# A change to a kernel

A Trainium2 kernel in raw Bass. Each change is traced through the code before it is run; then its result is given, and at the end why.

## The inputs

From the reference program:

~~~python
kernel_name = 'mk_cond_resid_d4_seqx_r4_aa3ea5'
~~~

The reference program's inputs, by name, type and shape:

~~~text
x: float32 [32, 256, 256]
fside_BxSxS_0: float32 [32, 256, 256]
itok_B_18_1004: int32 [32]
itok_B_0_8: int32 [32]
itok_B_0_7: int32 [32]
itok_B_0_2: int32 [32]
L0_cond_Wq: float32 [256, 256]
L0_cond_bq: float32 [256]
L0_cond_Wk: float32 [256, 256]
L0_cond_bk: float32 [256]
L0_cond_Wv: float32 [256, 256]
L0_cond_bv: float32 [256]
L0_cond_Wo: float32 [256, 256]
L0_cond_bo: float32 [256]
L0_cond_b_prev: float32 [1, 1, 256]
L0_cond_b_self: float32 [1, 1, 256]
L1_cond_W1: float32 [10, 256, 64]
L1_cond_b1: float32 [10, 64]
L1_cond_W2: float32 [10, 64, 256]
L1_cond_b2: float32 [10, 256]
L1_cond_gamma: float32 [10, 256]
L1_cond_beta: float32 [10, 256]
L2_cond_weight: float32 [8, 256, 256]
L2_cond_bias: float32 [8, 256]
L3_cond_W1: float32 [256, 64]
L3_cond_b1: float32 [64]
L3_cond_v: float32 [64]
~~~

## The kernel

This version passes the check below. Parts that the changes do not touch are left out, as marked.

~~~python
from contextlib import ExitStack
import numpy as np
import concourse.bass as bass
from concourse import mybir
F32 = mybir.dt.float32
F32R = mybir.dt.float32r
I32 = mybir.dt.int32
ALU = mybir.AluOpType
ACT = mybir.ActivationFunctionType
AX = mybir.AxisListType
B, S, D = 32, 256, 256
H, DH = 16, 16
P = 128
NC2 = D // P
PAIRS = H // 2
PH = PAIRS // 2
A1 = 64
LANG, SUBJ, KINDS = 10, 8, 3
VW = 32
NX = D + A1
NEG = -1e30
EPS = 1e-5
SCALE = 1.0 / 4.0
UNITS = 16
SPLIT = ((0, 0), (0, 1), (1, 0))
SK = 16 * (2 * (3 + 3) + 1)
FIRST, LAST = 6, 28
PIECES = [
# ... lines 29 to 34 left out
NAMES = [n for _, n, _, _ in PIECES]
def done(b, per=1, nth=None):
    nth = per if nth is None else nth
    if isinstance(b, int):
        return 0 if b < 0 else B * per if b >= B else b * per + nth
    return b * per + nth
def loaded(b, par):
    return max(0, 8 * (b - par) + 16) if isinstance(b, int) else 8 * (b - par) + 16
def before(b, unit):
    if isinstance(b, int):
        return max(0, min(b, B) * UNITS + unit) if b < B else B * UNITS
    return b * UNITS + unit
def block4(nc: bass.Bass, x, xT, sT, lens, lang, subj, kind, wq, bq, wk, bk, wv, bv, wo, bo, bprev,
# ... lines 48 to 50 left out
    with ctx:
        def sb(name, shape, dt=F32):
            return ctx.enter_context(nc.sbuf_tensor(name, shape, dt))
        def pb(name):
            return ctx.enter_context(nc.psum_tensor(name, [P, 512], F32))
        sems = {}
        def sem(name):
            if name not in sems:
                sems[name] = ctx.enter_context(nc.semaphore(name))
            return sems[name]
        qst = [sb(f"qst{i}", [P, PAIRS, 2 * S], F32R) for i in range(2)]
        kst = [sb(f"kst{i}", [P, PAIRS, S], F32R) for i in range(2)]
        xin = [sb(f"xin{i}", [P, NC2, S]) for i in range(2)]
        sin = [sb(f"sin{i}", [P, NC2, S]) for i in range(2)]
# ... lines 65 to 84 left out
        rec = sb("rec", [P, 2, H])
# ... lines 86 to 130 left out
        W = {n: [sb(f"W{n}{r}", [P, NC2, D], F32R) for r in range(2)] for n in ("q", "k", "v", "o")}
# ... lines 132 to 142 left out
        lwn = [flat[:, 2048 + 512 * i:2560 + 512 * i].rearrange("p (c n) -> p c n", c=NC2) for i in range(2)]
        lcat = [flat[:, 3072 + 320 * 2 * i:3072 + 320 * 2 * (i + 1)].rearrange("p (c n) -> p c n", c=NC2)
                for i in range(1)] + [x3[:, :, :]]
        eye2 = y
        w3s = x1b2[:, 0, 0:2 * A1].rearrange("p (c n) -> p c n", c=NC2)
# ... lines 148 to 150 left out
        btab = tv[0][0:SUBJ, :, :].rearrange("p a b -> p (a b)")[:, 0:NX]
# ... lines 152 to 157 left out
        SN = [pb(f"SN{i}") for i in range(2)]
        ST = [pb(f"ST{i}") for i in range(2)]
        PV = pb("PV")
        M = [pb(f"M{i}") for i in range(3)]
        bank = {n: M[k] for _, n, _, k in PIECES if k < 3} | {"q": PV, "x2T": PV}
        lws_d = nc.dram_tensor("lws", [SUBJ, P, 2 * NC2 * NX], F32, kind="Internal").ap()
        lbs_d = nc.dram_tensor("lbs", [SUBJ, NX], F32, kind="Internal").ap()
        mrow_d = nc.dram_tensor("mrows", [B, S], F32, kind="Internal").ap()
        lwst = [lwp[:, :, :, :], kst[1][:, :, :].rearrange("p a n -> p (a n)")[:, 0:2 * NC2 * NX].rearrange(
            "p (r c n) -> p r c n", r=2, c=NC2)]
        xT3, sT3 = (a.rearrange("b (c p) n -> b p c n", p=P) for a in (xT, sT))
        x4, o4 = (a.rearrange("b (c p) n -> b p c n", p=P) for a in (x, out))
        w1v = w1.rearrange("l (c p) n -> l p c n", p=P)
        pm3 = pmask_d.rearrange("k (c p) n -> k p c n", p=P)
        ld_w = sem("ld_w")
        ld_l = [sem("ld_l0"), sem("ld_l1")]
        set_dve = sem("set_dve")
        set_pe = sem("set_pe")
        set_act = sem("set_act")
        fold = sem("fold")
        cat = sem("cat")
        eyed = sem("eyed")
        lsplit = sem("lsplit")
        lsaved = sem("lsaved")
        saved = sem("saved")
        ready = sem("ready")
        block = ctx.enter_context(nc.Block())
        WL = 19
        def at_work(t):
            if not isinstance(t, int):
                return dict.fromkeys("ABCEFG", True)
            return {n: 0 <= t + o < B for n, o in zip("ABCEFG", (2, 1, 0, -1, -2, -3))}
        def steps(eng, step):
            for t in range(-2, FIRST):
                step(t, t % 2)
            with eng.Fori(FIRST, LAST, 2) as t:
                step(t, 0)
                step(t + 1, 1)
            for t in range(LAST, B + 3):
                step(t, t % 2)
        def tokens(a):
            return a.rearrange("(c p) n -> p c n", p=P)
        @block.sync
        def _(sp):
# ... lines 202 to 207 left out
            assert len(loads) == WL
            with nc.allow_non_contiguous_dma(reason="small constants"):
                for dst, src in loads:
                    sp.dma_start(dst, src).then_inc(ld_w, 16)
            sp.dma_start(idx[:, 0, :], lang).then_inc(sem("ld_i"), 16)
            sp.dma_start(idx[:, 1, :], subj).then_inc(sem("ld_i"), 16)
            sp.dma_start(idx[:, 2, :], kind).then_inc(sem("ld_i"), 16)
            for i in range(2):
                sp.dma_start(v3r[:, i, :], v3.to_broadcast([P, A1])).then_inc(sem("ld_v3"), 16)
            sp.wait_ge(sem("mask_split"), 1)
            sp.dma_start(mrow_d, mrows.bitcast(F32)).then_inc(saved, 16)
            sp.wait_ge(sem("btab"), 1)
            sp.dma_start(lbs_d, btab).then_inc(saved, 16)
            for i in range(2):
                sp.dma_start(lcat[i][:, :, 0:D], tokens(lwT[i])).then_inc(ld_l[i], 16)
                sp.dma_start(lwn[i], tokens(lw[i])).then_inc(ld_l[i], 16)
            for j in range(SUBJ):
                i = j % 2
                sp.wait_ge(lsplit, j + 1)
                sp.dma_start(lws_d[j], lwst[i].rearrange("p a b n -> p (a b n)").bitcast(F32)).then_inc(lsaved, 16)
                if j + 2 < SUBJ:
                    sp.wait_ge(fold, j + 1)
                    sp.dma_start(lcat[i][:, :, 0:D], tokens(lwT[j + 2])).then_inc(ld_l[i], 16)
                    sp.dma_start(lwn[i], tokens(lw[j + 2])).then_inc(ld_l[i], 16)
            sp.wait_ge(saved, 32)
            sp.wait_ge(lsaved, 16 * SUBJ)
            sp.wait_ge(sem("ld_i"), 48)
            def which(k, b, most):
                return sp.value_load(idx[0:1, k, bass.ds(b, 1)], min_val=0, max_val=most)
            def stack_q(half, b, par):
                at, pairs = slice(64 * half, 64 * half + 64), slice(PH * half, PH * half + PH)
                sp.wait_ge(saved, 32)
                sp.wait_ge(sem("qsplit"), done(b))
                sp.wait_ge(sem("st_ready"), done(b - 2, UNITS, UNITS // 2 * (1 + half)))
                for e in range(2):
                    for r in range(3):
                        row = 48 * e + 16 * r
                        sp.dma_start(qst[par][row:row + 16, pairs, e * S:e * S + S].bitcast(F32),
                                     qp[r % 2][at, e, :].bitcast(F32)).then_inc(sem(f"stack{half}"), 16)
                sp.dma_start(kst[par][96:97, pairs, :].bitcast(F32),
                             mrow_d[bass.ds(b, 1), :].unsqueeze(1).to_broadcast([1, PH, S])).then_inc(
                                 sem(f"stack{half}"), 16)
            def stack_k(half, b, par):
                at, pairs = slice(64 * half, 64 * half + 64), slice(PH * half, PH * half + PH)
                sp.wait_ge(saved, 32)
                sp.wait_ge(sem("ksplit"), done(b))
                for e in range(2):
                    for r in range(3):
                        row = 48 * e + 16 * r
                        sp.dma_start(kst[par][row:row + 16, pairs, :].bitcast(F32),
                                     kp[r // 2][at, e, :].bitcast(F32)).then_inc(sem(f"stack{half}"), 16)
            def step(t, par):
                on = at_work(t)
                odd = 1 - par
                if on["B"]:
                    stack_q(1, t + 1, odd)
                    stack_k(1, t + 1, odd)
                if on["C"]:
                    sp.wait_ge(saved, 32)
                    sp.wait_ge(sem("mrow1"), done(t))
                    sp.dma_start(qst[par][97:98, PH:PAIRS, :].bitcast(F32), mrow[:, :, :].bitcast(F32)).then_inc(sem("mput1"), 16)
                if not isinstance(t, int) or 0 <= t + 3 < B or t == -2:
                    for b, i in ([(0, 0), (1, 1)] if isinstance(t, int) and t == -2 else [(t + 3, odd)]):
                        sp.wait_ge(saved, 32)
                        sp.wait_ge(sem("xsplit"), done(b - 2))
                        sp.wait_ge(sem("ssplit"), done(b - 2))
                        sp.dma_start(xin[i][:], xT3[b]).then_inc(sem(f"ld_x{i}"), 16)
                        sp.dma_start(sin[i][:], sT3[b]).then_inc(sem(f"ld_s{i}"), 16)
                if on["E"]:
                    la = which(0, t - 1, LANG - 1)
                    sp.wait_ge(saved, 32)
                    sp.wait_ge(sem("wsplit"), done(t - 2))
                    sp.dma_start(w1raw[:], w1v[la]).then_inc(sem("ld_w12"), 16)
                    sp.dma_start(w2raw[:], w2[la].unsqueeze(0).to_broadcast([2, A1, D])).then_inc(sem("ld_w12"), 16)
                    sp.wait_ge(sem("hlo"), done(t - 2))
                    with nc.allow_non_contiguous_dma(reason="a bias a partition"):
                        sp.dma_start(b1c[:], b1[la].unsqueeze(0).to_broadcast([2, A1, 1])).then_inc(sem("ld_b1"), 16)
                if on["F"]:
                    su = which(1, t - 2, SUBJ - 1)
                    sp.wait_ge(saved, 32)
                    sp.wait_ge(sem("lin"), done(t - 3, 2))
                    sp.dma_start(lwp[:].rearrange("p a b n -> p (a b n)").bitcast(F32), lws_d[su]).then_inc(sem("ld_lw"), 16)
                    sp.wait_ge(sem("x3"), done(t - 3, 2))
                    sp.dma_start(lbr[:], lbs_d[bass.ds(su, 1), :].to_broadcast([P, NX])).then_inc(sem("ld_lb"), 16)
                if on["F"]:
                    ki = which(2, t - 2, KINDS - 1)
                    sp.wait_ge(saved, 32)
                    sp.wait_ge(sem("masked"), done(t - 3))
                    sp.wait_ge(sem("r3"), done(t - 3))
# ... lines 297 to 299 left out
                if on["B"]:
                    sp.wait_ge(saved, 32)
                    sp.wait_ge(sem("mrow0"), done(t + 1))
                    sp.dma_start(qst[odd][97:98, 0:PH, :].bitcast(F32), mrow[:, :, :].bitcast(F32)).then_inc(sem("mput0"), 16)
                if on["A"]:
                    stack_k(0, t + 2, par)
                if on["F"]:
                    sp.wait_ge(saved, 32)
                    sp.wait_ge(sem("gained"), done(t - 2))
                if on["E"]:
                    sp.dma_start(gar[:], gamma[bass.ds(la, 1), :].to_broadcast([P, D])).then_inc(sem("ld_ga"), 16)
                if on["G"]:
                    sp.wait_ge(saved, 32)
                    sp.wait_ge(sem("outs"), done(t - 3, 2))
                    sp.dma_start(o4[t - 3], ob[odd][:]).then_inc(sem(f"stored{odd}"), 16)
                if on["C"]:
                    lb_ = which(0, t, LANG - 1)
                    sp.wait_ge(saved, 32)
                    sp.wait_ge(sem("x1"), done(t - 1))
                    sp.dma_start(xr[:], x4[t]).then_inc(sem("ld_xr"), 16)
                    sp.wait_ge(sem("x1sum"), done(t - 1))
                    sp.dma_start(b2r[:], b2[bass.ds(lb_, 1), :].to_broadcast([P, D])).then_inc(sem("ld_b"), 16)
                    sp.dma_start(ber[:], beta[bass.ds(lb_, 1), :].to_broadcast([P, D])).then_inc(sem("ld_b"), 16)
            steps(sp, step)
            for i in range(2):
                sp.wait_ge(sem(f"stored{i}"), 16 * B // 2)
        @block.tensor
        def _(pe):
            def three(dst, left, right):
                n = 0
                for c in range(NC2):
                    for a, b in SPLIT:
                        last = nc.tensor.matmul(dst, left(a, c), right(b, c), start=n == 0, stop=n == 5)
                        n += 1
                return last
            def turn(dst, src):
                for c in range(NC2):
                    for i in range(2):
                        last = nc.tensor.transpose(dst[:, c * S + i * P:c * S + i * P + P],
                                                   src[:, i, c * P:c * P + P], ident[:])
                return last
            pe.wait_ge(ld_w, 16 * WL)
            for n, w, col in ((0, "q", 4), (2, "k", 6), (4, "k", 4)):
                for e in range(2):
                    for c in range(NC2):
                        nc.tensor.matmul(M[0][:, n + e:n + e + 1], raw[w][:, c, e * P:e * P + P],
                                         bcol[:, col + c:col + c + 1], start=c == 0, stop=c == 1)
            pe.wait_ge(set_dve, 2)
            for c in range(NC2):
                nc.tensor.matmul(M[1][:, 0:D], bvb[:, c, :], raw["o"][:, c, :], start=c == 0, stop=c == 1)
            for c in range(NC2):
                last = nc.tensor.matmul(M[2][0:SUBJ, 0:A1], lbTs[:, c, 0:SUBJ], w3s[:, c, :],
                                        start=c == 0, stop=c == 1)
            last.then_inc(set_pe, 1)
            for j in range(SUBJ):
                i = j % 2
                pe.wait_ge(eyed, j + 1)
                if j >= 2:
                    pe.wait_ge(lsplit, j - 1)
                for hc in range(NC2):
                    for oc in range(NC2):
                        last = nc.tensor.matmul(SN[i][:, hc * A1:hc * A1 + A1], lwn[i][:, oc, hc * P:hc * P + P],
                                                w3s[:, oc, :], start=oc == 0, stop=oc == 1)
                last.then_inc(fold, 1)
            pe.wait_ge(ready, 1)
            READER = {"q": ("qf", 1, 1), "k": ("kf", 1, 1), "ks": ("prod", 1, 1), "v": ("v", 1, 1),
                      "vs": ("vself", 1, 1), "ss": ("nself", 1, 1), "m0": ("mrow0", 1, 1),
                      "m1": ("mrow1", 1, 1), "num0": ("nv", 2, 1), "num1": ("nv", 2, 2),
                      "aT": ("aTlo", 1, 1), "wo": ("x1", 1, 1), "x1T": ("x1Tlo", 1, 1), "h": ("hlo", 1, 1),
                      "ad": ("y", 1, 1), "x2T": ("x2Tlo", 1, 1), "lin0": ("x3", 2, 1), "lin1": ("x3", 2, 2),
                      "srep": ("masked", 1, 1), "pT": ("p3T", 1, 1), "pool": ("outs", 2, 2),
                      "pv0": ("pvt", 2, 1), "pv1": ("pvt", 2, 2)}
            def step(t, par):
                on = at_work(t)
                odd = 1 - par
# ... lines 375 to 390 left out
                def group(g, b, i):
# ... lines 392 to 398 left out
                    for kb in range(2):
                        for j in range(4):
                            last = nc.tensor.matmul(PV[32 * j:32 * j + 32, (g % 2) * S:(g % 2) * S + S],
                                                    vaug[i][:, kb, 4 * g + j, :], pt[:, g % 2, kb, j, :],
                                                    start=kb == 0, stop=kb == 1)
                    last.then_inc(sem("pv_done"), 1)
                def unit(s):
                    pair, half = s // 2, s % 2
                    if on["C"]:
                        if s == 0 or s == UNITS // 2:
                            pe.wait_ge(sem(f"mput{s // 8}"), done(t, 16))
                        pe.wait_ge(sem("exp_done"), before(t, s - 1) if s else before(t - 1, UNITS - 1))
                        nc.tensor.matmul(ST[s % 2][:], kst[par][0:98, pair, half * P:half * P + P],
                                         qst[par][0:98, pair, :], start=True, stop=True).then_inc(sem("st_ready"), 1)
                    if on["B"]:
                        if s == 0 or s == UNITS // 2:
                            pe.wait_ge(sem(f"stack{s // 8}"), done(t + 1, SK))
                        pe.wait_ge(sem("maxed"), before(t + 1, s - 1) if s else before(t, UNITS - 1))
                        for e in range(2):
                            last = nc.tensor.matmul(SN[s % 2][:, e * S:e * S + S],
                                                    qst[odd][0:97, pair, e * S + half * P:e * S + half * P + P],
                                                    kst[odd][0:97, pair, :], start=True, stop=True)
                        last.then_inc(sem("sn_ready"), 1)
                def rows_of_maxima(half, b, i):
                    free(f"m{half}")
                    pe.wait_ge(sem(f"mneg{half}"), done(b))
                    for c in range(2):
                        last = nc.tensor.transpose(bank[f"m{half}"][0:8, c * P:c * P + P],
                                                   mneg[i][:, c, 8 * half:8 * half + 8].bitcast(F32), ident[:])
                    last.then_inc(sem(f"m{half}_pe"), 1)
                def project(name, w, src):
                    for e in range(2):
                        last = three(bank[name][:, e * S:e * S + S], lambda r, c: w[r][:, c, e * P:e * P + P],
                                     lambda r, c: src[r][:, c, :])
                    last.then_inc(sem(f"{name}_pe"), 1)
                def values(name, left, w):
                    for i in range(2):
                        last = three(bank[name][:, i * D:i * D + D], lambda r, c: left[r][:, c, i * P:i * P + P],
                                     lambda r, c: w[r][:, c, :])
                    last.then_inc(sem(f"{name}_pe"), 1)
                def queries_back(i):
                    free(f"num{i}")
                    pe.wait_ge(sem("pvt"), done(t - 1, 2))
                    for g in range(4):
                        last = nc.tensor.transpose(bank[f"num{i}"][:, g * P:g * P + P],
                                                   pvt[:, g, i * P:i * P + P], ident[:])
                    last.then_inc(sem("num_pe"), 1)
                def linear(i):
                    free(f"lin{i}")
                    pe.wait_ge(sem("x2Thi"), done(t - 2))
                    pe.wait_ge(sem("x2Tlo"), done(t - 2))
                    pe.wait_ge(sem("ld_lw"), done(t - 2, 16))
                    three(bank[f"lin{i}"][:, 0:NX], lambda r, c: x2T[r][:, c, i * P:i * P + P],
                          lambda r, c: lwp[:, r, c, :]).then_inc(sem("lin"), 1)
# ... lines 453 to 474 left out
                    pe.wait_ge(sem("ssplit"), done(t + 2))
# ... lines 476 to 491 left out
                if on["F"]:
# ... lines 493 to 495 left out
                    for i in range(2):
                        for r in range(2):
                            last = nc.tensor.matmul(bank["ad"][:, i * D:i * D + D], hst[:, i * P:i * P + P],
                                                    w2p[r][:], start=r == 0, stop=r == 1)
                    last.then_inc(sem("ad_pe"), 1)
                unit(6)
                if on["A"]:
                    free("k")
                    pe.wait_ge(sem("xhi"), done(t + 2))
                    pe.wait_ge(sem("xsplit"), done(t + 2))
                    project("k", W["k"], xs[par])
                unit(7)
# ... lines 508 to 512 left out
                if on["B"]:
# ... lines 514 to 516 left out
                    for i in range(2):
                        n = 0
                        for e in range(2):
                            for r in range(2):
# ... lines 521 to 523 left out
                                n += 1
                    last.then_inc(sem("ss_pe"), 1)
                if on["B"]:
                    free("v")
# ... lines 528 to 536 left out
                if on["G"]:
                    free("pool")
                    pe.wait_ge(sem("p3T"), done(t - 3))
                    for i in range(2):
                        for c in range(2):
                            last = nc.tensor.matmul(bank["pool"][:, i * D:i * D + D], p3T[:, c, i * P:i * P + P],
                                                    x3[:, c, 0:D], start=c == 0, stop=c == 1)
                    last.then_inc(sem("pool_pe"), 1)
                if on["B"]:
                    rows_of_maxima(0, t + 1, odd)
# ... lines 547 to 564 left out
                if on["F"]:
                    linear(0)
                if on["E"]:
                    free("x1T")
                    pe.wait_ge(sem("x1"), done(t - 1))
                    turn(bank["x1T"], x1).then_inc(sem("x1T_pe"), 1)
                unit(15)
                if on["F"]:
                    linear(1)
            steps(pe, step)
        @block.gpsimd
        def _(pool):
            nc.gpsimd.memset(mhalf[:], -0.5).then_inc(sem("pool_set"), 1)
            pool.wait_ge(sem("pool_set"), 1)
            pool.wait_ge(ready, 1)
            def hi(dst, src):
                pool.sem_inc(sem("waited_pool"), 1)
                return nc.gpsimd.tensor_scalar(dst, src, 1.0, 0.0, ALU.mult, ALU.add)
            def lo(dst, src, high):
                return nc.gpsimd.tensor_tensor(dst, src, high.bitcast(F32), ALU.subtract)
            def step(t, par):
                on = at_work(t)
                if on["A"]:
                    pool.wait_ge(sem("shi"), done(t + 2))
                    pool.wait_ge(sem("vs_pe"), done(t))
                    lo(ss[par][1][:], sin[par][:], ss[par][0][:]).then_inc(sem("ssplit"), 1)
                if on["C"]:
                    pool.wait_ge(sem("eself"), done(t))
# ... lines 593 to 604 left out
                if on["A"]:
                    pool.wait_ge(sem("xhi"), done(t + 2))
                    pool.wait_ge(sem("v_pe"), done(t))
                    lo(xs[par][1][:], xin[par][:], xs[par][0][:]).then_inc(sem("xsplit"), 1)
                if on["E"]:
                    pool.wait_ge(sem("nv"), done(t - 1, 2))
                    pool.wait_ge(sem("rec"), done(t - 1, 2))
                    nc.gpsimd.tensor_tensor(att[:].rearrange("p c (h d) -> p c h d", d=DH),
                                            nv[:].rearrange("p c (h d) -> p c h d", d=DH),
# ... lines 614 to 622 left out
                if on["F"]:
                    pool.wait_ge(sem("var"), done(t - 2))
                    pool.wait_ge(sem("normed"), done(t - 3))
                    pool.sem_inc(sem("waited_pool"), 1)
                    nc.gpsimd.tensor_scalar(veps[:], mv[:, :, 1], 1.0, EPS, ALU.mult, ALU.add).then_inc(sem("veps"), 1)
                    pool.wait_ge(sem("veps"), done(t - 2))
                    nc.gpsimd.tensor_tensor(rstd[:], veps[:], mhalf[:], ALU.pow).then_inc(sem("rstd"), 1)
                if on["A"]:
                    pool.wait_ge(sem("kf"), done(t + 2))
# ... lines 632 to 640 left out
                if on["E"]:
                    pool.wait_ge(sem("ld_xr"), done(t - 1, 16))
                    nc.gpsimd.tensor_tensor(xb[:], xr[:], bop[:].unsqueeze(1).to_broadcast([P, 2, D]),
                                            ALU.add).then_inc(sem("xb"), 1)
                    pool.wait_ge(sem("ld_w12"), done(t - 1, 32))
                    pool.wait_ge(sem("h_pe"), done(t - 2))
# ... lines 647 to 652 left out
                    lo(w2p[1][:], w2raw[:], w2p[0][:]).then_inc(sem("wsplit"), 1)
                    pool.wait_ge(sem("x1"), done(t - 1))
                    pool.wait_ge(sem("ld_b"), done(t - 1, 32))
                    pool.wait_ge(sem("y"), done(t - 2))
                    nc.gpsimd.tensor_tensor(x1b2[:], x1[:], b2r[:].unsqueeze(1).to_broadcast([P, 2, D]),
                                            ALU.add).then_inc(sem("x1b2"), 1)
                    pool.wait_ge(sem("x2"), done(t - 2))
                    nc.gpsimd.tensor_tensor(x1be[:], x1[:], ber[:].unsqueeze(1).to_broadcast([P, 2, D]),
                                            ALU.add).then_inc(sem("x1sum"), 1)
            steps(pool, step)
        @block.scalar
        def _(act):
            def copy(dst, src, bias=0.0):
                return nc.scalar.activation(dst, src, ACT.Identity, bias=bias)
            act.wait_ge(ready, 1)
            def halves(name):
                return bank[name][:].rearrange("p (c q) -> p c q", c=2)
            def step(t, par):
                on = at_work(t)
                odd = 1 - par
                def unit(s):
                    if not on["C"]:
                        return
                    g, kb = s // 4, s % 2
                    act.wait_ge(sem("st_ready"), before(t, s + 1))
                    if s % 4 == 0:
                        act.wait_ge(sem("pv_done"), max(0, 4 * t + g - 1) if isinstance(t, int) else 4 * t + g - 1)
                    nc.scalar.activation(pt[:, g % 2, kb, 2 * (s // 2 % 2):2 * (s // 2 % 2) + 2, :],
                                         ST[s % 2][:].rearrange("p (h q) -> p h q", h=2), ACT.Exp,
                                         scale=SCALE).then_inc(sem("exp_done"), 1)
                def groups(b, k):
                    act.wait_ge(sem("pv_done"), done(b, 4, 2 * k + 2))
                    act.wait_ge(sem("num_pe"), done(b - 1, 2))
                    copy(pvt[:, 2 * k:2 * k + 2, :], PV[:].rearrange("p (g q) -> p g q", g=2)).then_inc(sem("pvt"), 1)
                unit(0)
                if on["A"]:
                    act.wait_ge(sem(f"ld_s{par}"), loaded(t + 2, par))
                    act.wait_ge(sem("vs_pe"), done(t))
                    copy(ss[par][0][:], sin[par][:]).then_inc(sem("shi"), 1)
                if on["C"]:
                    act.wait_ge(sem("m1_pe"), done(t))
                    act.wait_ge(sem("mput0"), done(t, 16))
                    copy(mrow[:], bank["m1"][0:PAIRS, 0:S].rearrange("p (c q) -> p c q", c=2)).then_inc(sem("mrow1"), 1)
                    act.wait_ge(sem("earg"), done(t))
                    act.wait_ge(sem("tv"), done(t - 2))
# ... lines 698 to 702 left out
                if on["G"]:
                    act.wait_ge(sem("x3"), done(t - 3, 2))
                    act.wait_ge(sem("tvv"), done(t - 4))
                    nc.scalar.activation(th[:], x3[:, :, D:NX], ACT.Tanh).then_inc(sem("tanh"), 1)
                unit(2)
                if on["F"]:
# ... lines 709 to 712 left out
                if on["A"]:
                    act.wait_ge(sem(f"ld_x{par}"), loaded(t + 2, par))
                    act.wait_ge(sem("v_pe"), done(t))
                    copy(xs[par][0][:], xin[par][:]).then_inc(sem("xhi"), 1)
                unit(3)
                if on["A"]:
# ... lines 719 to 721 left out
                    for e in range(2):
                        copy(qf[:, e, :], bank["q"][:, e * S:e * S + S], bqc[:, e:e + 1]).then_inc(sem("qe" if e == 0 else "qf"), 1)
                unit(4)
                unit(5)
# ... lines 726 to 734 left out
                if on["A"]:
                    act.wait_ge(sem("k_pe"), done(t + 2))
                    act.wait_ge(sem("ksplit"), done(t + 1))
                    for e in range(2):
                        copy(kf[:, e, :], bank["k"][:, e * S:e * S + S], bkc[:, e:e + 1]).then_inc(sem("ke" if e == 0 else "kf"), 1)
                unit(8)
                if on["G"]:
                    act.wait_ge(sem("pT_pe"), done(t - 3))
                    act.wait_ge(sem("pool_pe"), done(t - 4))
                    copy(p3T[:], halves("pT")).then_inc(sem("p3T"), 1)
                unit(9)
                if on["B"]:
# ... lines 747 to 750 left out
                if on["E"]:
                    act.wait_ge(sem("aT_pe"), done(t - 1))
                    act.wait_ge(sem("wo_pe"), done(t - 2))
                    copy(aT[0][:], halves("aT")).then_inc(sem("aThi"), 1)
                unit(10)
                if on["C"]:
                    groups(t, 0)
                unit(11)
                if on["F"]:
                    act.wait_ge(sem("x2T_pe"), done(t - 2))
                    act.wait_ge(sem("lin"), done(t - 3, 2))
                    copy(x2T[0][:], halves("x2T")).then_inc(sem("x2Thi"), 1)
                if on["B"]:
                    act.wait_ge(sem("m0_pe"), done(t + 1))
                    act.wait_ge(sem("mput1"), done(t, 16))
                    copy(mrow[:], bank["m0"][0:PAIRS, 0:S].rearrange("p (c q) -> p c q", c=2)).then_inc(sem("mrow0"), 1)
                unit(12)
                unit(13)
                if on["B"]:
                    act.wait_ge(sem("vs_pe"), done(t + 1))
                    act.wait_ge(sem("tv"), done(t))
                    copy(vself[:], halves("vs")).then_inc(sem("vself"), 1)
                unit(14)
                unit(15)
                if on["E"]:
                    act.wait_ge(sem("x1T_pe"), done(t - 1))
                    act.wait_ge(sem("h_pe"), done(t - 2))
                    copy(x1T[0][:], halves("x1T")).then_inc(sem("x1Thi"), 1)
            steps(act, step)
        @block.vector
        def _(dve):
            def wide(n):
                return bank[n][:].rearrange("p (c q) -> p c q", c=2)
            link = sem("set_dve_order")
            n_link = [0]
            def after(ins):
                n_link[0] += 1
                ins.then_inc(link, 1)
                dve.wait_ge(link, n_link[0])
            for i in range(2):
                nc.vector.memset(qst[i][0:96].bitcast(F32), 0.0).then_inc(link, 1)
                nc.vector.memset(qst[i][96:98].bitcast(F32), 1.0).then_inc(link, 1)
                nc.vector.memset(vaug[i][:, :, :, DH + 1:VW], 0.0).then_inc(link, 1)
                nc.vector.memset(vaug[i][:, :, :, DH:DH + 1], 1.0).then_inc(link, 1)
            n_link[0] += 8
            dve.wait_ge(link, n_link[0])
            dve.wait_ge(ld_w, 16 * WL)
            after(nc.vector.tensor_copy(lenf[:], leni[:]))
            nc.vector.tensor_scalar(mrows, kid, lenf[:, 0:1], NEG, ALU.is_ge, ALU.mult).then_inc(sem("mask_split"), 1)
            for n in ("q", "k", "v", "o"):
# ... lines 801 to 803 left out
            for c in range(NC2):
                nc.vector.tensor_copy(bvb[:, c, :], bcol[:, 8 + c:9 + c].to_broadcast([P, P])).then_inc(set_dve, 1)
            dve.wait_ge(set_pe, 1)
            bias = M[0]
            after(nc.vector.tensor_tensor(bqc[:], bias[:, 0:2], bcol[:, 0:2], ALU.add))
            after(nc.vector.tensor_tensor(bkc[:], bias[:, 2:4], bcol[:, 2:4], ALU.add))
            after(nc.vector.tensor_tensor(bsc[:], bias[:, 4:6], bcol[:, 2:4], ALU.add))
            after(nc.vector.tensor_tensor(bop[:], M[1][:, 0:D], bos, ALU.add))
            nc.vector.tensor_tensor(btab[:, D:NX], M[2][0:SUBJ, 0:A1], b3s, ALU.add).then_inc(sem("btab"), 1)
            for j in range(SUBJ):
                i = j % 2
                dve.wait_ge(ld_l[i], 32 * (j // 2 + 1))
                nc.vector.tensor_tensor(lwn[i], lwn[i], eye2[:], ALU.add).then_inc(eyed, 1)
                after(nc.vector.tensor_tensor(lcat[i][:, :, 0:D], lcat[i][:, :, 0:D], eye2[:], ALU.add))
                dve.wait_ge(fold, j + 1)
                after(nc.vector.tensor_copy(lcat[i][:, :, D:NX],
                                            SN[i][:, 0:2 * A1].rearrange("p (c n) -> p c n", c=NC2)))
                if j >= 2:
                    dve.wait_ge(lsaved, 16 * (j - 1))
                after(nc.vector.tensor_copy(lwst[i][:, 0], lcat[i]))
                nc.vector.tensor_tensor(lwst[i][:, 1], lcat[i], lwst[i][:, 0].bitcast(F32),
                                        ALU.subtract).then_inc(lsplit, 1)
            dve.wait_ge(lsplit, SUBJ)
            dve.wait_ge(lsaved, 16 * SUBJ)
            dve.wait_ge(saved, 32)
            for i in range(2):
                after(nc.vector.memset(kst[i][96:98].bitcast(F32), 1.0))
            nc.vector.memset(rec[:], 0.0).then_inc(ready, 1)
            dve.wait_ge(sem("ld_v3"), 32)
            def step(t, par):
                on = at_work(t)
                odd = 1 - par
                def maxima(half, b, i):
                    hs = slice(8 * half, 8 * half + 8)
                    dve.wait_ge(sem("nself"), done(b))
                    dve.wait_ge(sem("maxed"), before(b, 8 * half + 8))
                    dve.wait_ge(sem(f"m{half}_pe"), done(b - 2))
                    return nc.vector.scalar_tensor_tensor(out=mneg[i][:, :, hs], in0=mx[i][:, :, hs], scalar=-1.0,
                                                          in1=nself[i][:, :, hs], op0=ALU.mult, op1=ALU.min)
                def unit(s):
                    if not on["B"]:
                        return
                    dve.wait_ge(sem("sn_ready"), before(t + 1, s + 1))
                    if s < 2:
                        dve.wait_ge(sem("earg"), done(t - 1))
                    nc.vector.tensor_reduce(out=mx[odd][:, s % 2, 2 * (s // 2):2 * (s // 2) + 2],
                                            in_=SN[s % 2][:].rearrange("p (h k) -> p h k", h=2),
                                            op=ALU.max, axis=AX.X).then_inc(sem("maxed"), 1)
                def low(dst, name, high):
                    return nc.vector.tensor_tensor(dst[:], wide(name), high[:].bitcast(F32), ALU.subtract)
                def numerators(i):
# ... lines 855 to 859 left out
                    nc.vector.tensor_tensor(tot[:, i, :], v4[:, :, DH], eself[odd][:, i, :],
                                            ALU.add).then_inc(sem("tot"), 1)
                    nc.vector.tensor_tensor(nv[:, i, :].rearrange("p (h d) -> p h d", d=DH), v4[:, :, 0:DH],
                                            tv[odd][:, i, :].rearrange("p (h d) -> p h d", d=DH),
                                            ALU.add).then_inc(sem("nv"), 1)
                    dve.wait_ge(sem("tot"), done(t - 1, 2, i + 1))
                    nc.vector.reciprocal(rec[:, i, :], tot[:, i, :]).then_inc(sem("rec"), 1)
                def third(i, b):
                    dve.wait_ge(sem("lin"), done(b, 2, i + 1))
                    dve.wait_ge(sem("ld_lb"), done(b, 16))
                    dve.wait_ge(sem("tanh"), done(b - 1))
                    dve.wait_ge(sem("pool_pe"), done(b - 1))
                    dve.wait_ge(sem("outs"), done(b - 1, 2))
                    nc.vector.tensor_tensor(x3[:, i, :], bank[f"lin{i}"][:, 0:NX], lbr[:],
                                            ALU.add).then_inc(sem("x3"), 1)
                if on["C"]:
                    maxima(1, t, par).then_inc(sem("mneg1"), 1)
# ... lines 877 to 885 left out
                if on["B"]:
# ... lines 887 to 890 left out
                    for e in range(2):
                        nc.vector.scalar_tensor_tensor(out=pr[:, e, :], in0=bank["ks"][:, e * S:e * S + S],
                                                       scalar=bsc[:, e:e + 1], in1=qf[:, e, :], op0=ALU.add,
                                                       op1=ALU.mult).then_inc(sem("pr0" if e == 0 else "prod"), 1)
                unit(2)
                if on["G"]:
# ... lines 897 to 900 left out
                    dve.wait_ge(sem("srep_pe"), done(t - 4))
                    nc.vector.tensor_reduce(out=sc[:], in_=tvv[:], op=ALU.add, axis=AX.X).then_inc(sem("sc"), 1)
                unit(3)
                if on["F"]:
# ... lines 905 to 1006 left out
def kernel(**a):
    import concourse.bacc as bacc
    from concourse.bass_utils import run_bass_kernel_spmd
    def c(v):
        return np.ascontiguousarray(v)
# ... lines 1012 to 1020 left out
    data = {
# ... lines 1022 to 1037 left out
        "kidx": np.tile(np.arange(S, dtype=np.float32), (B, 1)), "pmask": pmask,
    }
    nc = bacc.Bacc("TRN2", target_bir_lowering=False, num_devices=1)
    aps = [nc.dram_tensor(f"in_{n}", v.shape, mybir.dt.from_np(v.dtype), kind="ExternalInput").ap()
           for n, v in data.items()]
    o = nc.dram_tensor("out_0", (B, S, D), F32, kind="ExternalOutput").ap()
    by = dict(zip(data, aps))
# ... lines 1045 to 1051 left out
~~~

## The check

Each version is built for the chip and then run in the instruction-level simulator with its race detector on. The run must end, and the outputs must be finite and agree with the reference within bounds. A version can fail by a data race, a semaphore race, a deadlock, NaN or inf, wrong values, a read of memory that it has not written, or a refusal by the build. The simulator fills memory that was never written with NaN and refuses most reads of bytes that still belong to an earlier tile.

## Change 1, to the kernel above

~~~diff
--- before.py
+++ after.py
@@ -177,10 +177,13 @@
         fold = sem("fold")
         cat = sem("cat")
         eyed = sem("eyed")
+        eyec = sem("eyec")
+        lhi = sem("lhi")
         lsplit = sem("lsplit")
         lsaved = sem("lsaved")
         saved = sem("saved")
         ready = sem("ready")
+        tables = sem("tables")
         block = ctx.enter_context(nc.Block())
         WL = 19
         def at_work(t):
@@ -188,7 +191,9 @@
                 return dict.fromkeys("ABCEFG", True)
             return {n: 0 <= t + o < B for n, o in zip("ABCEFG", (2, 1, 0, -1, -2, -3))}
         def steps(eng, step):
-            for t in range(-2, FIRST):
+            step(-1, 1)
+            eng.wait_ge(tables, 1)
+            for t in range(0, FIRST):
                 step(t, t % 2)
             with eng.Fori(FIRST, LAST, 2) as t:
                 step(t, 0)
@@ -214,24 +219,13 @@
             sp.dma_start(idx[:, 2, :], kind).then_inc(sem("ld_i"), 16)
             for i in range(2):
                 sp.dma_start(v3r[:, i, :], v3.to_broadcast([P, A1])).then_inc(sem("ld_v3"), 16)
+            for b in range(2):
+                sp.dma_start(xin[b][:], xT3[b]).then_inc(sem(f"ld_x{b}"), 16)
+                sp.dma_start(sin[b][:], sT3[b]).then_inc(sem(f"ld_s{b}"), 16)
             sp.wait_ge(sem("mask_split"), 1)
             sp.dma_start(mrow_d, mrows.bitcast(F32)).then_inc(saved, 16)
             sp.wait_ge(sem("btab"), 1)
             sp.dma_start(lbs_d, btab).then_inc(saved, 16)
-            for i in range(2):
-                sp.dma_start(lcat[i][:, :, 0:D], tokens(lwT[i])).then_inc(ld_l[i], 16)
-                sp.dma_start(lwn[i], tokens(lw[i])).then_inc(ld_l[i], 16)
-            for j in range(SUBJ):
-                i = j % 2
-                sp.wait_ge(lsplit, j + 1)
-                sp.dma_start(lws_d[j], lwst[i].rearrange("p a b n -> p (a b n)").bitcast(F32)).then_inc(lsaved, 16)
-                if j + 2 < SUBJ:
-                    sp.wait_ge(fold, j + 1)
-                    sp.dma_start(lcat[i][:, :, 0:D], tokens(lwT[j + 2])).then_inc(ld_l[i], 16)
-                    sp.dma_start(lwn[i], tokens(lw[j + 2])).then_inc(ld_l[i], 16)
-            sp.wait_ge(saved, 32)
-            sp.wait_ge(lsaved, 16 * SUBJ)
-            sp.wait_ge(sem("ld_i"), 48)
             def which(k, b, most):
                 return sp.value_load(idx[0:1, k, bass.ds(b, 1)], min_val=0, max_val=most)
             def stack_q(half, b, par):
@@ -259,20 +253,19 @@
             def step(t, par):
                 on = at_work(t)
                 odd = 1 - par
-                if on["B"]:
+                if on["B"] and not (isinstance(t, int) and t == -1):
                     stack_q(1, t + 1, odd)
                     stack_k(1, t + 1, odd)
                 if on["C"]:
                     sp.wait_ge(saved, 32)
                     sp.wait_ge(sem("mrow1"), done(t))
                     sp.dma_start(qst[par][97:98, PH:PAIRS, :].bitcast(F32), mrow[:, :, :].bitcast(F32)).then_inc(sem("mput1"), 16)
-                if not isinstance(t, int) or 0 <= t + 3 < B or t == -2:
-                    for b, i in ([(0, 0), (1, 1)] if isinstance(t, int) and t == -2 else [(t + 3, odd)]):
-                        sp.wait_ge(saved, 32)
-                        sp.wait_ge(sem("xsplit"), done(b - 2))
-                        sp.wait_ge(sem("ssplit"), done(b - 2))
-                        sp.dma_start(xin[i][:], xT3[b]).then_inc(sem(f"ld_x{i}"), 16)
-                        sp.dma_start(sin[i][:], sT3[b]).then_inc(sem(f"ld_s{i}"), 16)
+                if not isinstance(t, int) or 2 <= t + 3 < B:
+                    sp.wait_ge(saved, 32)
+                    sp.wait_ge(sem("xsplit"), done(t + 1))
+                    sp.wait_ge(sem("ssplit"), done(t + 1))
+                    sp.dma_start(xin[odd][:], xT3[t + 3]).then_inc(sem(f"ld_x{odd}"), 16)
+                    sp.dma_start(sin[odd][:], sT3[t + 3]).then_inc(sem(f"ld_s{odd}"), 16)
                 if on["E"]:
                     la = which(0, t - 1, LANG - 1)
                     sp.wait_ge(saved, 32)
@@ -320,6 +313,26 @@
                     sp.wait_ge(sem("x1sum"), done(t - 1))
                     sp.dma_start(b2r[:], b2[bass.ds(lb_, 1), :].to_broadcast([P, D])).then_inc(sem("ld_b"), 16)
                     sp.dma_start(ber[:], beta[bass.ds(lb_, 1), :].to_broadcast([P, D])).then_inc(sem("ld_b"), 16)
+            for i in range(2):
+                sp.dma_start(lcat[i][:, :, 0:D], tokens(lwT[i])).then_inc(ld_l[i], 16)
+                sp.dma_start(lwn[i], tokens(lw[i])).then_inc(ld_l[i], 16)
+            for j in range(SUBJ):
+                i = j % 2
+                sp.wait_ge(lsplit, j + 1)
+                sp.wait_ge(lhi, j + 1)
+                if j + 2 < SUBJ:
+                    sp.wait_ge(fold, j + 1)
+                    sp.dma_start(lcat[i][:, :, 0:D], tokens(lwT[j + 2])).then_inc(ld_l[i], 16)
+                    sp.dma_start(lwn[i], tokens(lw[j + 2])).then_inc(ld_l[i], 16)
+                sp.dma_start(lws_d[j], lwst[i].rearrange("p a b n -> p (a b n)").bitcast(F32)).then_inc(lsaved, 16)
+                if j == 3:
+                    step(-2, 0)
+                if j == 5:
+                    stack_q(1, 0, 0)
+                    stack_k(1, 0, 0)
+            sp.wait_ge(lsaved, 16 * SUBJ)
+            sp.wait_ge(sem("ld_i"), 48)
+            sp.wait_ge(tables, 1)
             steps(sp, step)
             for i in range(2):
                 sp.wait_ge(sem(f"stored{i}"), 16 * B // 2)
@@ -351,17 +364,6 @@
                 last = nc.tensor.matmul(M[2][0:SUBJ, 0:A1], lbTs[:, c, 0:SUBJ], w3s[:, c, :],
                                         start=c == 0, stop=c == 1)
             last.then_inc(set_pe, 1)
-            for j in range(SUBJ):
-                i = j % 2
-                pe.wait_ge(eyed, j + 1)
-                if j >= 2:
-                    pe.wait_ge(lsplit, j - 1)
-                for hc in range(NC2):
-                    for oc in range(NC2):
-                        last = nc.tensor.matmul(SN[i][:, hc * A1:hc * A1 + A1], lwn[i][:, oc, hc * P:hc * P + P],
-                                                w3s[:, oc, :], start=oc == 0, stop=oc == 1)
-                last.then_inc(fold, 1)
-            pe.wait_ge(ready, 1)
             READER = {"q": ("qf", 1, 1), "k": ("kf", 1, 1), "ks": ("prod", 1, 1), "v": ("v", 1, 1),
                       "vs": ("vself", 1, 1), "ss": ("nself", 1, 1), "m0": ("mrow0", 1, 1),
                       "m1": ("mrow1", 1, 1), "num0": ("nv", 2, 1), "num1": ("nv", 2, 2),
@@ -571,12 +573,26 @@
                 unit(15)
                 if on["F"]:
                     linear(1)
+            for j in range(SUBJ):
+                i = j % 2
+                if j == 2:
+                    pe.wait_ge(ready, 1)
+                    step(-2, 0)
+                pe.wait_ge(eyed, j + 1)
+                if j >= 2:
+                    pe.wait_ge(cat, j - 1)
+                for hc in range(NC2):
+                    for oc in range(NC2):
+                        last = nc.tensor.matmul(SN[i][:, hc * A1:hc * A1 + A1], lwn[i][:, oc, hc * P:hc * P + P],
+                                                w3s[:, oc, :], start=oc == 0, stop=oc == 1)
+                last.then_inc(fold, 1)
+            pe.wait_ge(cat, SUBJ)
             steps(pe, step)
         @block.gpsimd
         def _(pool):
+            nc.gpsimd.memset(qst[1][0:96].bitcast(F32), 0.0).then_inc(sem("pool_set"), 1)
             nc.gpsimd.memset(mhalf[:], -0.5).then_inc(sem("pool_set"), 1)
-            pool.wait_ge(sem("pool_set"), 1)
-            pool.wait_ge(ready, 1)
+            pool.wait_ge(sem("pool_set"), 2)
             def hi(dst, src):
                 pool.sem_inc(sem("waited_pool"), 1)
                 return nc.gpsimd.tensor_scalar(dst, src, 1.0, 0.0, ALU.mult, ALU.add)
@@ -659,12 +675,19 @@
                     pool.wait_ge(sem("x2"), done(t - 2))
                     nc.gpsimd.tensor_tensor(x1be[:], x1[:], ber[:].unsqueeze(1).to_broadcast([P, 2, D]),
                                             ALU.add).then_inc(sem("x1sum"), 1)
+            pool.wait_ge(ld_w, 16 * WL)
+            for j in range(SUBJ):
+                i = j % 2
+                if j == 2:
+                    pool.wait_ge(ready, 1)
+                    step(-2, 0)
+                pool.wait_ge(ld_l[i], 32 * (j // 2 + 1))
+                nc.gpsimd.tensor_tensor(lcat[i][:, :, 0:D], lcat[i][:, :, 0:D], eye2[:], ALU.add).then_inc(eyec, 1)
             steps(pool, step)
         @block.scalar
         def _(act):
             def copy(dst, src, bias=0.0):
                 return nc.scalar.activation(dst, src, ACT.Identity, bias=bias)
-            act.wait_ge(ready, 1)
             def halves(name):
                 return bank[name][:].rearrange("p (c q) -> p c q", c=2)
             def step(t, par):
@@ -776,6 +799,20 @@
                     act.wait_ge(sem("x1T_pe"), done(t - 1))
                     act.wait_ge(sem("h_pe"), done(t - 2))
                     copy(x1T[0][:], halves("x1T")).then_inc(sem("x1Thi"), 1)
+            for j in range(SUBJ):
+                i = j % 2
+                if j == 2:
+                    act.wait_ge(ready, 1)
+                    step(-2, 0)
+                act.wait_ge(fold, j + 1)
+                if j >= 2:
+                    act.wait_ge(lsplit, j - 1)
+                    act.wait_ge(lsaved, 16 * (j - 1))
+                act.wait_ge(ld_l[i], 32 * (j // 2 + 1))
+                copy(lcat[i][:, :, D:NX], SN[i][:, 0:2 * A1].rearrange("p (c n) -> p c n", c=NC2)).then_inc(cat, 1)
+                act.wait_ge(cat, j + 1)
+                act.wait_ge(eyec, j + 1)
+                copy(lwst[i][:, 0], lcat[i]).then_inc(lhi, 1)
             steps(act, step)
         @block.vector
         def _(dve):
@@ -787,8 +824,9 @@
                 n_link[0] += 1
                 ins.then_inc(link, 1)
                 dve.wait_ge(link, n_link[0])
+            nc.vector.memset(qst[0][0:96].bitcast(F32), 0.0).then_inc(link, 1)
+            nc.vector.memset(kst[0][96:98].bitcast(F32), 1.0).then_inc(link, 1)
             for i in range(2):
-                nc.vector.memset(qst[i][0:96].bitcast(F32), 0.0).then_inc(link, 1)
                 nc.vector.memset(qst[i][96:98].bitcast(F32), 1.0).then_inc(link, 1)
                 nc.vector.memset(vaug[i][:, :, :, DH + 1:VW], 0.0).then_inc(link, 1)
                 nc.vector.memset(vaug[i][:, :, :, DH:DH + 1], 1.0).then_inc(link, 1)
@@ -810,25 +848,26 @@
             after(nc.vector.tensor_tensor(bsc[:], bias[:, 4:6], bcol[:, 2:4], ALU.add))
             after(nc.vector.tensor_tensor(bop[:], M[1][:, 0:D], bos, ALU.add))
             nc.vector.tensor_tensor(btab[:, D:NX], M[2][0:SUBJ, 0:A1], b3s, ALU.add).then_inc(sem("btab"), 1)
+            nc.vector.memset(rec[:], 0.0).then_inc(link, 1)
+            n_link[0] += 1
+            dve.wait_ge(link, n_link[0])
+            dve.wait_ge(sem("btab"), 1)
+            dve.sem_inc(ready, 1)
+            def eye(j):
+                dve.wait_ge(ld_l[j % 2], 32 * (j // 2 + 1))
+                nc.vector.tensor_tensor(lwn[j % 2], lwn[j % 2], eye2[:], ALU.add).then_inc(eyed, 1)
+            eye(0)
             for j in range(SUBJ):
                 i = j % 2
-                dve.wait_ge(ld_l[i], 32 * (j // 2 + 1))
-                nc.vector.tensor_tensor(lwn[i], lwn[i], eye2[:], ALU.add).then_inc(eyed, 1)
-                after(nc.vector.tensor_tensor(lcat[i][:, :, 0:D], lcat[i][:, :, 0:D], eye2[:], ALU.add))
-                dve.wait_ge(fold, j + 1)
-                after(nc.vector.tensor_copy(lcat[i][:, :, D:NX],
-                                            SN[i][:, 0:2 * A1].rearrange("p (c n) -> p c n", c=NC2)))
-                if j >= 2:
-                    dve.wait_ge(lsaved, 16 * (j - 1))
-                after(nc.vector.tensor_copy(lwst[i][:, 0], lcat[i]))
+                if j + 1 < SUBJ:
+                    eye(j + 1)
+                dve.wait_ge(lhi, j + 1)
                 nc.vector.tensor_tensor(lwst[i][:, 1], lcat[i], lwst[i][:, 0].bitcast(F32),
                                         ALU.subtract).then_inc(lsplit, 1)
-            dve.wait_ge(lsplit, SUBJ)
             dve.wait_ge(lsaved, 16 * SUBJ)
             dve.wait_ge(saved, 32)
-            for i in range(2):
-                after(nc.vector.memset(kst[i][96:98].bitcast(F32), 1.0))
-            nc.vector.memset(rec[:], 0.0).then_inc(ready, 1)
+            nc.vector.memset(kst[1][96:98].bitcast(F32), 1.0).then_inc(tables, 1)
+            dve.wait_ge(tables, 1)
             dve.wait_ge(sem("ld_v3"), 32)
             def step(t, par):
                 on = at_work(t)
~~~

### Trace

1. The hunks in order.
 - Semaphores `eyec`, `lhi` and `tables` are added.
 - `steps` begins with `step(-1, 1)`, then waits `tables`, then runs t = 0..5. `step(-2, 0)` leaves it.
 - SP: `xin`/`sin` for b = 0, 1 load early. The table loop moves below `step`, loads j+2 before saving j, and calls `step(-2, 0)` at j = 3 and `stack_q/k(1, 0, 0)` at j = 5. `step` skips the half-1 stack at t = -1 and loads only b >= 2.
 - PE: the fold loop moves below `step`, runs `step(-2, 0)` at j = 2, and waits `cat` where it waited `lsplit`.
 - Pool: memsets `qst[1]`, adds `eye2` to `lcat`, runs `step(-2, 0)` at j = 2.
 - ACT: copies SN to `lcat[D:NX]`, writes `lwst[:, 0]`, runs `step(-2, 0)` at j = 2.
 - DVE: `rec` memset and `ready` move up; `eye(j + 1)` runs ahead; only the subtraction stays in the loop; the `kst[1]` memset raises `tables`.

2. Startup counts. DVE's first memsets now number 2 + 2·3 = 8, matching `n_link[0] += 8`. Pool waits `pool_set` >= 2 for two memsets, so both have finished. Is `qst[1]` zeroed before SP stacks into it? The first such DMA waits `qsplit` and SP's `tables` wait. Which engine raises `qsplit` is left out. `qst[1]` is first stacked for b = 1, after `ssplit` of Pool feeds `project`, and Pool passed `pool_set` 2 before that. This closes.

3. `ready`. DVE runs `rec` memset, waits `link`, waits `btab` 1, then `dve.sem_inc(ready, 1)`. A sequencer increment is no completion signal by itself, but both waits precede it, so the `M[0..2]` reads, `bqc`, `bkc` and the memsets are complete. VectorE's queue is strict FIFO (the Trainium skill, PSUM page). The W splits in lines 801 to 803 are left out; the waited instructions come after them.

4. Table loop, j = 0. SP loads `lcat[0]`, `lwn[0]` (`ld_l[0]` = 32) and the pair for 1. DVE `eye(0)` gives `eyed` 1; PE folds into `SN[0]`, `fold` 1. ACT waits `fold` 1, `ld_l[0]` 32, writes `lcat[0][D:NX]`, `cat` 1, waits `cat` 1 and `eyec` 1, writes `lwst[0][:, 0]`, `lhi` 1. DVE runs `eye(1)` (initial load), waits `lhi` 1, subtracts, `lsplit` 1. SP waits `lsplit` 1, `lhi` 1, `fold` 1, reloads, saves.
 Every reader of `lcat[0]` and `lwn[0]` is finished at the reload: Pool through `eyec` inside `lhi`, ACT through `lhi`, DVE through `lsplit`, PE through `fold`.

5. j = 1 needs `eye(2)` first on DVE, that is `ld_l[0]` 64, issued by SP at j = 0. It is not circular: SP at j = 0 needs only `lsplit` 1. At j = 6 DVE runs `eye(7)`, wanting `ld_l[1]` 128, loaded at SP j = 5, which wants `lsplit` 6. At j = 7 no eye is left.

6. SN reuse: PE at j waits `cat` j - 1, so `SN[0]` at j = 2 is rewritten after ACT's copy 0. Before `steps`, `cat` >= 8 covers the `SN` writes of `unit`. ACT at j waits `lsplit` j - 1 before rewriting `lcat[D:NX]`, which covers DVE's old read.

7. Does `lsaved` 16·(j - 1) prove that save j - 2 landed? At j = 2 ACT wants 16, while save 1 may also be in flight if `lsplit` 2 has come. The DMA page warns that two DMAs in flight on one semaphore can meet such a count early. The old DVE wait had the same count, the same queue and the same possible second save: `lsplit` 2 preceded it there too. The exposure on silicon is real by that page; the change neither widens it nor gives the simulator a new kind of wait, since the earlier form went through the same detector. It remains a small doubt.

8. `step(-2, 0)`: only A is on (t + 2 = 0). Does it deadlock? ACT, PE and Pool enter at j = 2, having finished j = 0, 1: ACT needs `fold` 2 and `eyec` 2, Pool needs `ld_l`, PE needs `eyed` 2, and none awaits another's step -2. Inside, ACT waits `ld_s0`/`ld_x0` 16 (SP's early loads; `loaded(0, 0)` = 16) and `vs_pe` 0; Pool waits `shi`, `xhi`; PE waits `xsplit`, `ssplit`. SP runs its copy at j = 3 after `lhi` 4, when ACT has left step -2; its `ksplit` wait is Pool's A work. SP's DVE dependence is through `lsplit` 4, reached without SP.

9. DVE never calls `step(-2, 0)`. Printed DVE work is in B, C, E, F, G; lines 905 to 1006 are left out. The printed readers of A's banks `q` and `k` are `qf` and `kf`, ACT's. No missing increment shows.

10. Stack accounting for b = 0. Half 1: SP at j = 5 gives 6 + 1 + 6 = 13 DMAs, 208 = SK. `step(-1)` skips it, so it is counted once. Half 0's `stack_k` is printed under A in `step(-2)`; its `stack_q` is presumably in a hidden line. These write `qst[0]`, `kst[0]` only, not `kst[1]`, which still holds `lwst[1]`. `kst[0][96:98]` was set to 1 at the start, and row 96 is replaced by the mask after `saved` 32. `which` is not used with E, F and C off, so waiting `ld_i` later is harmless.

11. `step(-1, 1)` before `tables` on PE, ACT and Pool: what can still hold table data? `lwp` is `lwst[0]`, refilled in F by SP. `x3` is `lcat[1]`, F. `x1b2` is `w3s`, written by Pool in E. `y` is `eye2`. `tv[0]` is `btab`; its first user is C at t = 0. E, F and C are off at -1, and the next step stands behind `eng.wait_ge(tables, 1)`. SP itself waits `tables` before `step(-1)`, so `kst[1]` is stacked after all saves and the ones memset. What `flat`, `raw` and `mrows` lie over is left out.

12. Progress to `tables`: PE blocks in `step(-1)` on `maxed`, which DVE gives after `tables`; DVE needs `lsaved` 128 and `saved` 32, which need SP's loop, ACT's and PE's table loops only, all earlier in program order. No cycle.

13. Early `xin` loads: SP at t = -1 loads b = 2 into `xin[0]` after `xsplit` and `ssplit` reach done(0) = 1, and `ld_x0` then goes to 32 = loaded(2, 0). At t = 28, b = 31 is loaded; t = 29 skips. In the loop, `t + 1` equals the old b - 2.

14. Operands: ACT reads `SN` in PSUM and writes SBUF; Pool touches SBUF only; all start partitions are 0 or 96. The two 64-column pieces match `[P, 2, 64]`.

15. Weighing: the riskiest new access is `kst[1]`, table staging until the last save and then stacked; SP's `wait_ge(tables, 1)` behind DVE's `lsaved` 128 closes it. Residual doubt is in hidden aliases and the shared `lsaved` count. The forecast is a pass.

Verdict before the run: it passes the check (chance of passing: 80 in 100).

### Result

The version failed with a semaphore race.

~~~text
SemaphoreRace: Activation (I-6707) waits for semaphore $112 lsaved >= 16, which can be met by SP (I-93) (incremented it to 16) and also by SP (I-99) (incremented it to 32): on hardware the wait may pass after either.
~~~

## Trying a fix

Step 7 found it. ACT's wait at j = 2 is `lsaved` >= 16. I-93 is save 0 and I-99 is save 1, which `lsplit` 2 and `lhi` 2 already release. One semaphore for each `lwst` slot is needed, with both counts waited for at the end.

~~~diff
--- before.py
+++ after.py
@@ -181,5 +181,5 @@
         lhi = sem("lhi")
         lsplit = sem("lsplit")
-        lsaved = sem("lsaved")
+        lsaved = [sem("lsaved0"), sem("lsaved1")]
         saved = sem("saved")
         ready = sem("ready")
@@ -325,5 +325,5 @@
                     sp.dma_start(lcat[i][:, :, 0:D], tokens(lwT[j + 2])).then_inc(ld_l[i], 16)
                     sp.dma_start(lwn[i], tokens(lw[j + 2])).then_inc(ld_l[i], 16)
-                sp.dma_start(lws_d[j], lwst[i].rearrange("p a b n -> p (a b n)").bitcast(F32)).then_inc(lsaved, 16)
+                sp.dma_start(lws_d[j], lwst[i].rearrange("p a b n -> p (a b n)").bitcast(F32)).then_inc(lsaved[i], 16)
                 if j == 3:
                     step(-2, 0)
@@ -331,5 +331,6 @@
                     stack_q(1, 0, 0)
                     stack_k(1, 0, 0)
-            sp.wait_ge(lsaved, 16 * SUBJ)
+            for i in range(2):
+                sp.wait_ge(lsaved[i], 16 * SUBJ // 2)
             sp.wait_ge(sem("ld_i"), 48)
             sp.wait_ge(tables, 1)
@@ -808,5 +809,5 @@
                 if j >= 2:
                     act.wait_ge(lsplit, j - 1)
-                    act.wait_ge(lsaved, 16 * (j - 1))
+                    act.wait_ge(lsaved[i], 16 * (j // 2))
                 act.wait_ge(ld_l[i], 32 * (j // 2 + 1))
                 copy(lcat[i][:, :, D:NX], SN[i][:, 0:2 * A1].rearrange("p (c n) -> p c n", c=NC2)).then_inc(cat, 1)
@@ -865,5 +866,6 @@
                 nc.vector.tensor_tensor(lwst[i][:, 1], lcat[i], lwst[i][:, 0].bitcast(F32),
                                         ALU.subtract).then_inc(lsplit, 1)
-            dve.wait_ge(lsaved, 16 * SUBJ)
+            for i in range(2):
+                dve.wait_ge(lsaved[i], 16 * SUBJ // 2)
             dve.wait_ge(saved, 32)
             nc.vector.memset(kst[1][96:98].bitcast(F32), 1.0).then_inc(tables, 1)
~~~

Before ACT's iteration j, slot i has had exactly j // 2 saves, and its next one waits `lhi` j + 1, so it is ordered after ACT's wait. The final waits take four saves per slot, 64 each, and count every increment. One more semaphore is used. The remaining risk is a second fault that the first hid, in the moved `step(-2, 0)` or in aliases on left-out lines; a pass is more likely than not. Chance of passing: 72 in 100.

The patched version passed the check.

The pass bears out one semaphore per slot: the fault is cured, no overlap is given up, and ACT's `lsaved` wait no longer counts the other slot's saves. That I-93 and I-99 are saves 0 and 1 is read from the printed order, not shown by the run. The final per-slot waits were not tested alone, and the patched version was not run on a chip.

## Why change 1 failed

By the Trainium skill's DMA page, two DMAs in flight on one semaphore can fill a count early, so on a chip ACT could overwrite bytes still being saved (not run). The old loop waited for `ld_l[i]` first. That reload followed the save on the same 16 engines, and its increment lands after their earlier writes, so it covered the save; that the checker reasons likewise is likely. Change 1 reloads first.

The trace in hindsight. Step 7 reached the failing wait and quoted the right warning, then closed on "the old DVE wait had the same count, the same queue and the same possible second save". Those three points hold, but the wait at the head of that trip was not compared. In the old loop DVE first waited `ld_l[i]` for the load of j, and SP had issued that load after save j - 2. Step 4 even wrote down the new order, "reloads, saves", without asking which wait had relied on the old one.

In the new code ACT's `ld_l` wait also stands after the `lsaved` wait, and moving it up alone would not help, since the load now precedes the save. So "the change neither widens it" is false, and the earlier form's pass was no evidence for the new wait, because the load now precedes the save.

Step 15 then named the shared count only as residual doubt, below `kst[1]`. The patched version keeps the new order of reload and save and passes. The counts in steps 2, 5, 10 and 13 stand on recount.

Two smaller claims do not hold as worded. Step 8 says `lsplit` 4 is "reached without SP", but DVE runs `eye(4)` first, which waits for the load that SP issues at j = 2. Step 12 says "ACT's and PE's table loops only", but ACT also waits for `eyec`, which Pool's table loop raises. Neither makes a cycle.

To carry over. When a change swaps two DMAs on one queue, list the waits on the later one's semaphore that also covered the earlier one. A shared completion semaphore that was safe behind such a wait may need one semaphore per buffer slot afterwards.
